# A change to a kernel

A Trainium2 kernel in raw Bass. Each change is traced through the code before it is run; then its result is given, and at the end why.

## The inputs

The reference program's inputs, by name, type and shape:

~~~text
x: float32 [8, 64, 224, 224]
L0_conv_W_id: float32 [64, 64, 3, 3]
L0_conv_b_id: float32 [64]
L0_conv_W_dl: float32 [64, 64]
L0_conv_b_dl: float32 [64]
L0_conv_W_al: float32 [64, 64]
L0_conv_b_al: float32 [64]
L0_conv_W1_low: float32 [4, 64]
L0_conv_W2_low: float32 [64, 4]
L0_conv_W_dh: float32 [192, 192]
L0_conv_b_dh: float32 [192]
L0_conv_W_ah: float32 [192, 192]
L0_conv_b_ah: float32 [192]
L0_conv_W1_high: float32 [12, 192]
L0_conv_W2_high: float32 [192, 12]
L0_conv_W_enc: float32 [64, 256, 3, 3]
L0_conv_b_enc: float32 [64]
~~~

## The kernel

This version passes the check below. Parts that the changes do not touch are left out, as marked.

~~~python
from collections import namedtuple
from contextlib import ExitStack
import numpy as np
import concourse.bass as bass
from concourse import mybir
ALU = mybir.AluOpType
ACT = mybir.ActivationFunctionType
AX = mybir.AxisListType
F32 = mybir.dt.float32
F16 = mybir.dt.float16
B, C, H, W = 8, 64, 224, 224
HW = H * W
G = 32
P = 128
HALF = H // 2
EPS = 1e-5
TAPS = 9
WP = W + 2
R = 8
NB = HALF // R
RH = R + 2
NT = 2 * W
XS = 3
NREC = HALF // 2
# ... lines 25 to 28 left out
LB = B - 1
# ... lines 30 to 32 left out
ER = 8
NE = H // ER
EH = ER + 2
CH = 4
NTILE = W // 4
NI = 6
NODES = [0.0, 0.75, -0.75, 1.5, -1.5]
STEP = 0.75
VW = NI * NTILE
MN = CH * NTILE
EN = ER * W // 2
D_EVEN_AT = 6952
SMALL_AT = 14136
KEPT = HALF - 7 * (1 + 2 + 4)
CG = 8
NGR = C // CG
HR = HALF
# ... lines 50 to 55 stand in the diff
          -0.8037387518059161, 0.49761866763201545, 0.02963552764599851, -0.07576571478927333]
MX = [0, 0, 6, 0, 0, 1, 1, 4, 5, 1, 3, 0, 0, 0, 3, 2]
MY = [0, 1, 0, 5, 2, 0, 2, 0, 0, 6, 0, 4, 6, 3, 5, 2]
NK = len(MX)
NF = 7
SUM_L = float(np.sum(DEC_LO) ** 3)
SUM_H = float(np.sum(DEC_LO) ** 2 * np.sum(DEC_HI))
NG = 2 * NF
# ... lines 64 to 68 left out
def input_transform():
    at = np.array([[p ** k for p in NODES] + [1.0 if k == 3 else 0.0] for k in range(4)])
# ... lines 71 to 77 left out
def constants():
# ... lines 79 to 92 left out
    fw = np.zeros((H, 2, NI, NTILE))
    bt = input_transform()
    for t in range(NTILE):
        for j in range(NI):
# ... lines 97 to 105 stand in the diff
    for p in range(P):
        for k, q in enumerate((p ^ 1, p ^ C, p ^ 1 ^ C)):
# ... lines 108 to 116 left out
    inside = np.zeros((6, 3, 2, NTILE), np.float16)
    for ky in range(3):
        for kind in range(3):
            if 0 <= ky - 1 + (0, 1, H - 1)[kind] < H:
                inside[3 + ky, kind, 0, 0] = 1.0
                inside[3 + ky, kind, 1, NTILE - 1] = 1.0
            else:
                inside[ky, kind] = -1.0
# ... lines 125 to 131 stand in the diff
        "ident": np.concatenate([np.eye(C), np.eye(C)], axis=0).astype(f),
        "pick": pick.astype(f),
        "dsum": dsum.astype(f),
        "inside": inside.reshape(6, 3 * 2 * NTILE),
# ... lines 136 to 142 stand in the diff
        def sem(stack, name):
            return stack.enter_context(nc.semaphore(name))
        ps = top.enter_context(nc.psum_tensor("ps", [P, 8, 512], F32))
        psum = [ps[:, i, :] for i in range(8)]
        partner = sb(top, "partner", [P, 3, P])
        mv_all = sb(top, "mv_all", [P, LB, 2])
        norm_all = sb(top, "norm_all", [P, B, 2])
        w_max = sb(top, "w_max", [P, 1])
        b_id = sb(top, "b_id", [P, 1])
        big = sb(top, "big", [P, 2 * ROWS])
        early, e_map = big[:, 0:2 * SX], big[:, 2 * SX:2 * ROWS]
        rows = [big[0:HALF, k * ROWS:k * ROWS + ROWS].rearrange("w (r s c) -> w r s c", r=HR, s=2) for k in range(2)]
        pool_of = sb(top, "pool_of", [P, C * W])
        e_max = sb(top, "e_max", [P, 4])
        einv = sb(top, "einv", [P, 1])
# ... lines 158 to 160 left out
        rows_out = [sem(top, f"rows_out{k}") for k in range(2)]
        step_in = [sem(top, f"step_in{k}") for k in range(2)]
        with ExitStack() as mid:
            images, ahead = main(nc, x, t, out, ps, psum, sb, sem, top, pool_of, early, e_map, partner, mv_all, norm_all, w_max, unit)
            shared = [sb(mid, f"shared{k}", [P, NI * 3 * C]) for k in range(2)]
            weff = [m[:, :].bitcast(F16).rearrange("p (s i y e) -> p s i y e", s=2, i=NI, y=3) for m in shared]
            late = 2 * SX + 4608
            u32 = big[:, late:late + 2 * NI * 3 * C].rearrange("p (s i y e) -> p s i y e", s=2, i=NI, y=3)
            late += 2 * NI * 3 * C
            b32, bn = [big[:, late + 4 * C * k:late + 4 * C * (k + 1)] for k in range(2)]
            late += 8 * C
            even = big[:, late:late + 4 * C].rearrange("p (k y e) -> p k y e", k=2, y=2)
            b16 = big[:, late:late + 2 * C].bitcast(F16)
            assert late + 4 * C <= ROWS
            xg = [pool_of[0:HALF, GS * g:GS * g + GS].rearrange("h (a c w) -> h a c w", a=2, c=CG) for g in range(NGR)]
            at = [0]
            def carve(lanes, n, dt, pattern, **sizes):
# ... lines 178 to 193 stand in the diff
            assert spot == D_EVEN_AT - 4 * MN and 3 * GS <= spot <= 4 * GS - 7 * C
            ab = carve(P, 4 * MN, F32, "p (k a n) -> p k a n", k=2, a=2)
            d_even = carve(P, 2 * EH * VW, F16, "p (b r s n) -> p b r s n", b=2, r=EH, s=2)
            bw = carve(P, 2 * C, F16, "p (i e) -> p i e", i=4)
            records7 = carve(P, NREC * 6, F32, "p (n k) -> p n k", k=6)
            assert at[0] <= SMALL_AT
            spare = [m[:, TAPS * C:2 * TAPS * C] for m in shared]
# ... lines 201 to 210 left out
            def spread_max(pe):
                pe.wait_ge(emax_part, 5)
                pe.matmul(psum[7][:, 0:P], emx[:, 5:6].broadcast_to((P, P)), partner[:, 0, :], start=True, stop=True).then_inc(emax_all, 1)
            link = Link(cleared, einv_ready, b32_in, act_rows, dve_rows, first_split, emx, emax_part, emax_all, spread_max, sx, stat_in, unit)
            with ExitStack() as pre:
# ... lines 216 to 219 left out
                placed = {"wa_high": spare[1][0:96, 0:6 * C].rearrange("p (g n) -> p g n", g=2),
                          "w2_high": spare[1][0:12, 6 * C:9 * C],
# ... lines 222 to 231 stand in the diff
                    first.sync(sp)
                    maps.sync(sp)
# ... lines 234 to 250 left out
                def _(pool):
                    first.gpsimd(pool)
                    maps.gpsimd(pool)
                    images.gpsimd(pool)
# ... lines 255 to 271 stand in the diff
        fh = sb(s1, "fh", [HALF, 2, NS1])
        records = sb(s1, "records", [HALF, C, 2, 6])
        w32 = shared[0][:, 0:TAPS * C].rearrange("p (t e) -> p t e", t=TAPS)
        wmx = sb(s1, "wmx", [P, 2])
        mhalf = sb(s1, "mhalf", [P, 1])
        lane_var = sb(s1, "lane_var", [P, 1])
# ... lines 278 to 283 stand in the diff
        z = sb(s1, "z", [12, 2])
        sg = sb(s1, "sg", [96, 3])
# ... lines 286 to 291 left out
        at = [2 * C]
# ... lines 293 to 307 left out
        group_in = [sem(top, f"group_in{i}") for i in range(NGR)]
        w_in = sem(top, "w_in")
# ... lines 310 to 315 stand in the diff
        wmax_part = sem(top, "wmax_part")
# ... lines 317 to 325 left out
        row_ready = sem(top, "row_ready")
        normal = sem(top, "normal")
        dch = sem(top, "dch")
        t_done = sem(top, "t_done")
        s_ready = sem(top, "s_ready")
# ... lines 331 to 338 left out
        rows_first = sem(top, "rows_first")
# ... lines 340 to 361 left out
        FIRST = 24
        after = {"mean": 3, "variance": 9, "project": 15, "weigh": 23, "squeeze": 29, "excite": 33, "bias": 39,
                 "weights0": 45, "weights1": 49, "weights2": 53, "weights3": 57}
        stage_at = {n: s for s, n in after.items()}
        small, low_bank = psum[7], psum[6]
        def sync(sp):
            def load(k):
                wc, g = k // NGR, k % NGR
# ... lines 370 to 373 left out
            def write(k):
                wc, hh = part(k)
                sp.wait_ge(act_rows, scalar_rows(C * k + C))
                sp.wait_ge(dve_rows, vector_rows(C * k + C))
# ... lines 378 to 387 stand in the diff
            for s in range(2):
                sp.dma_start(w32[C * s:C * s + C, :, :], t["w_id"]).then_inc(w_in, 16)
                sp.dma_start(b_id[C * s:C * s + C, :], t["b_id"]).then_inc(w_in, 16)
            sp.dma_start(partner[:, :, :], t["partner"]).then_inc(consts_in, 16)
            for n in names:
                sp.dma_start(c3[n][(slice(None),) * len(t[n].shape)], t[n]).then_inc(consts_in, 16)
            for k in range(NGR, 2 * NGR):
# ... lines 395 to 397 left out
                sp.wait_ge(product, C + CG * g + CG)
                sp.wait_ge(measured, g + 1)
# ... lines 400 to 416 stand in the diff
                                 x[1, :, s * HALF + k * CR // 2:s * HALF + (k + 1) * CR // 2, :].rearrange("c h w -> c (h w)"))                      .then_inc(stat_in[k], 16)
            sp.wait_ge(ends_set, 1)
            for k in range(2):
# ... lines 420 to 433 stand in the diff
                for j in js:
                    for wc in range(2):
                        mm = pe.matmul(low_bank[:, j * NG:j * NG + NG], u_sum[:, wc, 2 * j:2 * j + 2, :].rearrange("w u c -> w (u c)"),
                                       c3["gw"][:, wc, :], start=(wc == 0), stop=(wc == 1))
                return mm
            def mean():
# ... lines 440 to 442 left out
                pe.matmul(small[:, 0:C], ones[:, :], mv[:, :, 0], start=True, stop=True).then_inc(mean_done, 1)
            def variance():
                pe.wait_ge(dev_ready, 1)
                pe.matmul(small[:, C:2 * C], ones[:, :], dev[:, 0, :], start=True, stop=True).then_inc(var_done, 1)
# ... lines 447 to 451 left out
            def weigh():
                pe.wait_ge(s_ready, 1)
# ... lines 454 to 459 left out
                mm.then_inc(y_done, 1)
# ... lines 461 to 513 left out
            for k in range(4):
                wc, hh = part(k)
                first = 0 if hh == 0 else N0
                width = N0 if hh == 0 else NS1 - N0
                length = HR + NF if hh == 0 else HR
                for c in range(C):
# ... lines 520 to 522 left out
                    elif n == 2 or hh == 0 and c % CG == 0:
                        pe.wait_ge(group_in[g], 32 * wc + 32)
# ... lines 525 to 536 left out
                    far_out = last_rows(psum[bank][0:HALF, :], 0, length)
                    pe.matmul(far_out, xg[g][:, far, c % CG, :], last_rows(fh[:, far, :], first, length),
# ... lines 539 to 545 stand in the diff
        def scalar(act):
# ... lines 547 to 558 left out
            def bias():
# ... lines 560 to 564 left out
                for j, kx, v in ((0, 0, -1.0), (3, 2, -64 / 27)):
                    for n in range(2):
# ... lines 567 to 579 stand in the diff
                        bank, _ = place(n)
                        act.wait_ge(product, n + 1)
                        length = HR + NF if hh == 0 else HR
                        ps = psum[bank][0:HALF, 0:2 * length].rearrange("w (s r) -> w s r", s=2)
# ... lines 584 to 587 left out
                    if k == LAST:
                        if c + 1 == after["excite"]:
                            excite()
# ... lines 591 to 597 stand in the diff
                        if c in (48, 52):
                            split_hi((c - 48) // 4)
            act.wait_ge(b32_in, 32)
        def vector(dve):
            count = [0]
            def step(ins):
                count[0] += 1
                ins.then_inc(dch, 1)
                dve.wait_ge(dch, count[0])
            def spread(pairs):
                return pairs.unsqueeze(2).broadcast_to((P, G, 2))
            def measure(k, c):
                wc, g = k // NGR, k % NGR
                if c == 0:
                    dve.wait_ge(group_in[g], 32 * wc + 32)
# ... lines 613 to 617 left out
            def aggregate(c):
                if c % CG == 0:
                    dve.wait_ge(measured, NGR + c // CG + 1)
                dve.bn_aggr(mv[:, c, :], records[:, c, :, :].rearrange("p a b -> p (a b)")).then_inc(aggregated, 1)
            gm = gmean.rearrange("p g a -> p (g a)")
            def mean():
# ... lines 624 to 629 stand in the diff
                dve.tensor_tensor(dev[:, 0, :], dev[:, 0, :], mv[:, :, 1], ALU.add).then_inc(dev_ready, 1)
                step(dve.tensor_tensor_reduce(masked[:, 0, :], gm, c3["ident"][:, :], -1.0, 0.0, ALU.mult, ALU.add,
                                              neg_m[:, 0:1]))
            def variance():
# ... lines 634 to 636 left out
                dve.tensor_tensor_reduce(masked[:, 1, :], gvar.rearrange("p g a -> p (g a)"), c3["ident"][:, :],
                                         1.0, 0.0, ALU.mult, ALU.add, lane_var[:, 0:1]).then_inc(var_ready, 1)
            def second_project():
# ... lines 640 to 658 left out
                ins.then_inc(s_ready, 1)
# ... lines 660 to 665 left out
            def weigh():
                dve.wait_ge(y_done, 1)
                for g in range(3):
                    m = C if g == 0 else 96
                    step(dve.tensor_tensor_reduce(junk[0:m, g, :], low_bank[0:m, 200 + NK * g:200 + NK * g + NK],
                                                  c3["pick"][0:m, g, :], 1.0, 0.0, ALU.mult, ALU.add,
                                                  yd[0:m, g:g + 1]))
# ... lines 673 to 680 stand in the diff
                dve.tensor_scalar(z[0:12, 1:2], low_bank[0:12, 257:258], 0.0, None, ALU.max).then_inc(z_ready, 1)
            def excite():
                dve.memset(inside[:, :, :, :], 0.0).then_inc(ends_set, 1)
            def bias():
# ... lines 685 to 694 left out
            def weights(k, part):
                sw, n = k // 2, k % 2
# ... lines 697 to 701 left out
                def node(i, w, p):
                    step(dve.scalar_tensor_tensor(u32[:, sw, i, ys, :], g[:, :, 1, :], p, w, ALU.mult, ALU.add))
# ... lines 704 to 710 stand in the diff
                if part == 1:
                    step(dve.scalar_tensor_tensor(q, g[:, :, 2, :], far * far, u32[:, sw, 0, ys, :], ALU.mult, ALU.add))
# ... lines 713 to 725 left out
            step(dve.memset(yd[:, :], 0.0))
# ... lines 727 to 733 stand in the diff
                                      apply_absolute_value=True).then_inc(wmax_part, 1)
# ... lines 735 to 738 left out
                for c in range(C):
                    n = C * k + c
                    if by_vector(n):
                        bank, _ = place(n)
                        dve.wait_ge(product, n + 1)
                        length = HR + NF if hh == 0 else HR
                        ps = psum[bank][0:HALF, 0:2 * length].rearrange("w (s r) -> w s r", s=2)
# ... lines 746 to 770 left out
            dve.reciprocal(einv[:, :], emx[:, 6:7]).then_inc(einv_ready, 1)
        def gpsimd(pool):
            pool.wait_ge(wmax_part, 1)
            pool.partition_all_reduce(wmx[:, 1:2], wmx[:, 0:1], P, bass.bass_isa.ReduceOp.max).then_inc(wmax_all, 1)
# ... lines 775 to 790 stand in the diff
                pool.wait_ge(s_high, 2 + u)
                pool.tensor_tensor(s_hl[u][:, :, :, 1, :].rearrange("w h r e -> w (h r) e"),
                                   s_in[u].rearrange("w h r e -> w (h r) e"),
                                   s_hl[u][:, :, :, 0, :].rearrange("w h r e -> w (h r) e"), ALU.subtract).then_inc(first_split, 1)
# ... lines 795 to 801 stand in the diff
        CHR, CHN = CR // 2, 2 * NCH
# ... lines 803 to 807 left out
        bias_summed = sem(top, "bias_summed")
# ... lines 809 to 815 stand in the diff
        gen_done = sem(top, "gen_done")
        hi_done = sem(top, "hi_done")
        lo_done = sem(top, "lo_done")
        carried = sem(top, "carried")
        conv_done = sem(top, "conv_done")
# ... lines 821 to 831 left out
        FIRST = EH - 1
# ... lines 833 to 839 left out
        def fresh(step):
# ... lines 841 to 846 stand in the diff
        def rows_of(u):
            return CH - 1 if u == NU - 1 else CH
# ... lines 849 to 855 left out
        LATE = (ROWS - 2 * SX) // EN
# ... lines 857 to 868 stand in the diff
                if k >= 4:
                    sp.wait_ge(stat_used, k - 3)
                j, c = k // CHN, k % CHN
                for s in range(2):
                    sp.dma_start(sx[k % 4][C * s:C * s + C, :],
                                 x[j + 1, :, s * HALF + c * CHR:s * HALF + c * CHR + CHR, :].rearrange("c h w -> c (h w)"))\
# ... lines 875 to 882 stand in the diff
            sp.wait_ge(dve_rows, 3 * C // 2)
# ... lines 884 to 899 left out
        def tensor(pe):
            def gen(tile, lhs):
                k = tile if tile < FIRST else (tile - FIRST) % ER
                if tile in (0, 1, 1 + CH):
                    pe.wait_ge(first_split, 1 + (tile + CH - 1) // CH)
# ... lines 905 to 907 left out
                if k >= 3:
                    pe.wait_ge(lo_done, tile - 2)
                elif k == 2 and tile >= FIRST + ER:
# ... lines 911 to 929 stand in the diff
                o = o.rearrange("p (r t) -> p r t", t=NTILE)
                column = slice(0, 0) if i in (1, 2) else slice(NTILE - 1, NTILE) if v else slice(0, 1)
# ... lines 932 to 934 left out
                for n, (a, b, kind, cols) in enumerate(parts):
                    m = inside[:, kind:kind + 1, v, cols].broadcast_to((P, b - a, cols.stop - cols.start))
                    mm = pe.matmul(o[:, a:b, cols], bw[:, j, :], m, start=False, stop=(n == len(parts) - 1))
                return mm
            def conv(step, bank, pair):
                n = step % 2
                for place, i in enumerate(pair):
                    o = [psum[bank][C * s:C * s + C, MN * place:MN * place + MN] for s in range(2)]
                    pieces = [(a, b, sw, ky) for a, b in ((0, 0), (0, 1), (1, 0)) for sw in range(2) for ky in range(3)]
# ... lines 944 to 964 left out
            for step in range(NE):
                for k in range(fresh(step)):
                    if step == 0 and k == 4:
# ... lines 968 to 970 left out
                        mm.then_inc(bias_summed, 1)
# ... lines 972 to 975 left out
                pe.wait_ge(lo_done, FIRST + ER * step - (step == NE - 1))
# ... lines 977 to 986 left out
                if fresh(step):
                    pe.wait_ge(lo_done, tile_of(step, 6))
# ... lines 989 to 996 left out
            ahead.conv_rest(pe)
        def scalar(act):
# ... lines 999 to 1005 stand in the diff
                act.copy(s_hl[u % 2][:, :, :, 0, :].rearrange("w h r e -> w (h r) e"),
                         s_in[u % 2].rearrange("w h r e -> w (h r) e")).then_inc(s_high, 1)
            def put(step):
# ... lines 1009 to 1012 left out
                for k in range(4):
                    ins = act.activation(o[:, k, :], z_of(step)[:, k, :], ACT.Identity, scale=e_max[:, k:k + 1], bias=b_id[:, 0:1])
                ins.then_inc(map_done, 1)
# ... lines 1016 to 1022 stand in the diff
                    act.wait_ge(leaky_done, step)
# ... lines 1024 to 1030 left out
            def copy_second(step):
# ... lines 1032 to 1036 left out
                act.activation(ab[:, 1, :, :], ps[:, 5:7, MN:2 * MN], ACT.Identity, bias=shift[:, 0:1]).then_inc(second_copied, 1)
            def high_weights(g):
                act.activation(of_nodes(weff[0], g), of_nodes(u32, g), ACT.Identity, scale=einv[:, 0:1]).then_inc(weights_high, 1)
            def full_weights(g):
                act.activation(of_nodes(u32, g), of_nodes(u32, g), ACT.Identity, scale=einv[:, 0:1]).then_inc(weights_full, 1)
            def bias():
# ... lines 1043 to 1045 left out
                act.activation(bn[0:38, :], b32[0:38, :], ACT.Identity, scale=einv[0:38, 0:1]).then_inc(bias_high, 1)
# ... lines 1047 to 1064 left out
            for step in range(NE):
# ... lines 1066 to 1086 left out
                if step + 1 < NE:
                    act.wait_ge(lo_done, FIRST + ER * step)
# ... lines 1089 to 1096 left out
                if step == 0:
                    split_hi(5)
                    for k in range(4):
                        act.activation(e_max[:, k:k + 1], emx[:, 6:7], ACT.Copy, scale=0.01 * STEP ** k).then_inc(e_max_set, 1)
# ... lines 1101 to 1108 left out
            act.wait_ge(map_done, NE)
        def vector(dve):
# ... lines 1111 to 1118 stand in the diff
                    return
                if i == 0 and k % CHN == 0 and k:
# ... lines 1121 to 1124 left out
                if i == 1:
                    ins.then_inc(stat_used, 1)
                    if k % CHN == CHN - 1:
                        dve.wait_ge(stat_used, k + 1)
                        dve.bn_aggr(mv_all[:, k // CHN, :], records[:, :, :].rearrange("p a b -> p (a b)")).then_inc(aggregated, 1)
# ... lines 1130 to 1134 left out
            def outer(step):
# ... lines 1136 to 1139 left out
                dve.tensor_tensor(z[:, 3, :], psum[4][:, MN:2 * MN], z[:, 3, :], ALU.add).then_inc(z_done, 1)
# ... lines 1141 to 1173 left out
                    stat(now)
                    now += 1
# ... lines 1176 to 1189 stand in the diff
                pool.tensor_tensor(of_nodes(weff[1], g), of_nodes(u32, g), of_nodes(weff[0], g), ALU.subtract).then_inc(weights_low, 1)
            def split_lo(u):
                pool.wait_ge(s_high, u - 1)
                pool.tensor_tensor(s_hl[u % 2][:, :, :, 1, :].rearrange("w h r e -> w (h r) e"),
                                   s_in[u % 2].rearrange("w h r e -> w (h r) e"),
                                   s_hl[u % 2][:, :, :, 0, :].rearrange("w h r e -> w (h r) e"), ALU.subtract).then_inc(s_split, 1)
            def inner(step):
                pool.wait_ge(ab_done, step + 1)
# ... lines 1198 to 1204 stand in the diff
                pool.tensor_tensor(z[:, 0, :], ab[:, 0, 0, :], ab[:, 0, 1, :], ALU.add)
# ... lines 1206 to 1209 left out
            def both_rows(step):
                pool.wait_ge(map_done, step + 1)
                if step % NB in MINIMAL:
                    rows = e_map[:, step * EN:(step + 1) * EN].rearrange("p (g q w) -> p g q w", g=2, q=2)
                    pool.tensor_tensor(rows[:, :, 1, :], rows[:, :, 1, :], rows[:, :, 0, :], ALU.add).then_inc(map_summed, 1)
            def leaky(step):
# ... lines 1216 to 1229 stand in the diff
            pool.wait_ge(bias_high, 1)
            pool.tensor_tensor(bw[32:38, :, :].rearrange("p i e -> p (i e)"), bn[32:38, :], b16[32:38, :], ALU.subtract).then_inc(bias_ready, 1)
# ... lines 1232 to 1268 left out
        def carve(n):
            late[0] += n
            return tail[:, late[0] - n:late[0]]
# ... lines 1272 to 1288 left out
        sums = pooled(AT_S, 2 * CH * W)
# ... lines 1290 to 1304 left out
        small = [SMALL_AT]
# ... lines 1306 to 1354 left out
        up, dn = slice(0, C), slice(C, P)
# ... lines 1356 to 1550 left out
        def product(pe, i, s, v, rows_of, bank, last):
            for kx in range(3):
                for h, u in ((0, 0), (1, 0), (0, 1)):
                    for r in range(2):
                        lanes = slice(C * r, C * r + C)
                        for k in range(2):
                            mm = pe.matmul(psum[bank + r][C * k:C * k + C, 0:NT], wt[i % 2][lanes, h, s, kx, :],
                                           v[u][lanes, rows_of(k), kx:kx + W], start=False, stop=last and kx == 2 and u == 1, skip_group_check=True)
            return mm
# ... lines 1560 to 1794 left out
        ahead = Ahead(load=load, weights_load=weights_load, dummies=dummies, pads=pads, norms=norms, spread=spread, build=build,
                      normed=lambda act: act.wait_ge(normed, 1), high=high, full=full, split=split, edges=edges, root=root_of, partners=partners,
                      sets=sets, spread_rows=spread_rows, clear=clear, first_seed=first_seed, conv_first=conv_first, conv_rest=conv_rest)
# ... lines 1798 to 1812 left out
        b_id=a["b_id"].reshape(C, 1),
# ... lines 1814 to 1835 left out
~~~

## The check

Each version is built for the chip and then run in the instruction-level simulator with its race detector on. The run must end, and the outputs must be finite and agree with the reference within bounds. A version can fail by a data race, a semaphore race, a deadlock, NaN or inf, wrong values, a read of memory that it has not written, or a refusal by the build. The simulator fills memory that was never written with NaN and refuses most reads of bytes that still belong to an earlier tile. The race detector takes semaphore waits and drains, with what follows from them, as order. Queue order serves between TensorE's matmuls and transposes, except in the row-tile case below; on another engine it does not order a compute instruction's write after an earlier compute instruction's read, whatever the distance. It also counts as data races, when nothing orders them, two engines on one PSUM bank and 32-partition quadrant, reads included; two matmuls from different row tiles of one tiling mode into one bank and quadrant; and two Pool instructions in which different Q7 cores both read or both write the same 16 partitions, the cores being counted from each operand's start partition. A wait on an engine's compute instruction covers its earlier compute instructions. Most reads of SBUF or PSUM bytes last written under another tensor's name are refused, padding included.

## Change 1, to the kernel above

~~~diff
--- before.py
+++ after.py
@@ -50,6 +50,9 @@
 GS = 2 * CG * HALF
 SX = CR * W
 ROWS = HR * P
+BLK = 56
+LANES = 64 + BLK
+HT = NTILE // 2
 DEC_LO = [-0.07576571478927333, -0.02963552764599851, 0.49761866763201545, 0.8037387518059161,
           0.29785779560527736, -0.09921954357684722, -0.012603967262037833, 0.0322231006040427]
 DEC_HI = [-0.0322231006040427, -0.012603967262037833, 0.09921954357684722, 0.29785779560527736,
@@ -97,9 +100,12 @@
             if 0 <= 4 * t - 1 + j < W:
                 fw[:, 0, :, t] += low[4 * t - 1 + j][:, None] * bt[:, j]
                 fw[:, 1, :, t] += high[4 * t - 1 + j][:, None] * bt[:, j]
-    fw = fw.reshape(H, 2 * VW)
-    fw_hi = fw.astype(np.float16)
-    fw_lo = (fw - fw_hi.astype(np.float64)).astype(np.float16)
+    fw = fw.reshape(H, 2 * NI, 2, HT).transpose(0, 2, 1, 3).reshape(H, 2 * VW)
+    blocks = np.zeros((2, BLK + 1, 2, 2 * VW))
+    blocks[:, :BLK] = np.roll(fw, 4, axis=0).reshape(2, 2, BLK, 2 * VW).transpose(1, 2, 0, 3)
+    blocks[0, BLK] = fw.sum(axis=0)
+    fw_hi = blocks.astype(np.float16)
+    fw_lo = (blocks - fw_hi.astype(np.float64)).astype(np.float16)
     total = moved.sum(axis=0)
     of_mean = np.outer(total, total).reshape(1, NG * NG).repeat(C, axis=0)
     partner = np.zeros((P, 3, P))
@@ -125,7 +131,7 @@
     f = np.float32
     return {
         "fh": fh.reshape(2, HALF, NS1).transpose(1, 0, 2).astype(f),
-        "fw": np.stack([fw_hi, fw_lo], 1).reshape(2, HALF, 2, 2 * VW).transpose(1, 0, 2, 3),
+        "fw": np.stack([fw_hi, fw_lo], 3),
         "gw": moved.reshape(2, HALF, NG).transpose(1, 0, 2).astype(f),
         "of_mean": of_mean.astype(f),
         "partner": partner.astype(f),
@@ -136,7 +142,7 @@
     }
 def conv_preact(nc, t, out):
     x = t["x"]
-    scratch = nc.dram_tensor("row_filtered", (2, HALF, H, P), F32, kind="Internal").ap()
+    scratch = nc.dram_tensor("row_filtered", (2, 2, BLK + 1, H, P), F32, kind="Internal").ap()
     with ExitStack() as top:
         def sb(stack, name, shape, dt=F32):
             return stack.enter_context(nc.sbuf_tensor(name, shape, dt))
@@ -178,16 +184,16 @@
                 v = pool_of[0:lanes, at[0]:at[0] + n]
                 at[0] += n
                 return (v if dt is F32 else v.bitcast(dt)).rearrange(pattern, **sizes)
-            s_in = [carve(HALF, 2 * CH * P, F32, "w (h r e) -> w h r e", h=2, r=CH) for k in range(2)]
+            s_in = [carve(LANES, 2 * CH * P, F32, "w (h r e) -> w h r e", h=2, r=CH) for k in range(2)]
             scale_row = carve(P, C, F32, "p c -> p c")
-            bias_row = carve(P, 2 * C, F32, "p (s c) -> p s c", s=2)
-            halo_hl = carve(HALF, 2 * P, F16, "w (h k e) -> w h k e", h=2, k=2)
+            at[0] += 2 * C
+            halo_hl = carve(LANES, 2 * P, F16, "w (h k e) -> w h k e", h=2, k=2)
             assert at[0] <= 2 * GS
-            fw = carve(HALF, 2 * 2 * VW, F16, "w (h b n) -> w h b n", h=2, b=2)
+            fw = carve(P, 2 * 2 * VW, F16, "w (h b n) -> w h b n", h=2, b=2)
             assert at[0] <= 3 * GS
-            s_hl = [carve(HALF, 2 * CH * P, F16, "w (h r k e) -> w h r k e", h=2, r=CH, k=2) for k in range(2)]
+            s_hl = [carve(LANES, 2 * CH * P, F16, "w (h r k e) -> w h r k e", h=2, r=CH, k=2) for k in range(2)]
             in_second = at[0] - 2 * CH * P
-            halo = pool_of[0:HALF, in_second:in_second + 2 * P].rearrange("w (h r e) -> w h r e", h=2, r=1)
+            halo = pool_of[0:LANES, in_second:in_second + 2 * P].rearrange("w (h r e) -> w h r e", h=2, r=1)
             assert in_second + 2 * P <= 3 * GS <= at[0]
             inside = carve(P, 3 * NTILE, F16, "p (a b n) -> p a b n", a=3, b=2)
             spot = at[0]
@@ -222,10 +228,10 @@
                           "ident": spare[0][:, 0:C], "wd_low": spare[0][0:C, C:2 * C]}
                 c3 = {n: placed[n] if n in placed else sb(pre, n, list(t[n].shape)) for n in names}
                 first = before_maps(nc, x, t, scratch, psum, sb, sem, rows, rows_out, step_in, xg, pool_of, spot, u_sum, mv, names, c3, partner, fw, halo, s_in,
-                                    s_hl, halo_hl, shared, spare, w_max, b_id, scale_row, bias_row, norm_all, u32, b32, even,
+                                    s_hl, halo_hl, shared, spare, w_max, b_id, scale_row, norm_all, u32, b32, even,
                                     inside, e_max, einv, top, d_even, bw, link)
             maps = encoder(nc, x, t, scratch, rows[1], rows_out, step_in, ps, psum, sb, sem, top, weff, u32, b32, bn, b16, shift, inside, e_max, einv, b_id, early,
-                           e_map, mv_all, fw, s_in, s_hl, halo_hl, d_even, ab, bw, records7, scale_row, bias_row, ahead, link)
+                           e_map, mv_all, fw, s_in, s_hl, halo_hl, d_even, ab, bw, records7, scale_row, ahead, link)
             with nc.Block() as block:
                 @block.sync
                 def _(sp):
@@ -255,17 +261,15 @@
 def scaled_rows(engine, v, scale_row):
     if v.shape[2] in (1, CH):
         vs = v.rearrange("w h r (s c) -> w (h r s) c", s=2)
-        return engine.tensor_tensor(vs, vs, scale_row[0:HALF, :].unsqueeze(1).broadcast_to(tuple(vs.shape)), ALU.mult)
+        return engine.tensor_tensor(vs, vs, scale_row[0:LANES, :].unsqueeze(1).broadcast_to(tuple(vs.shape)), ALU.mult)
     vs = v.rearrange("w h r (s c) -> w h (r s) c", s=2)
-    return engine.tensor_tensor(vs, vs, scale_row[0:HALF, :].unsqueeze(1).unsqueeze(1).broadcast_to(tuple(vs.shape)), ALU.mult)
-def shifted_rows(engine, v, bias_row):
-    bias = bias_row[0:HALF, :, :].rearrange("w s c -> w (s c)").unsqueeze(1)
-    if v.shape[2] in (1, CH):
-        vb = v.rearrange("w h r e -> w (h r) e")
-        return engine.tensor_tensor(vb, vb, bias.broadcast_to(tuple(vb.shape)), ALU.add)
-    return engine.tensor_tensor(v, v, bias.unsqueeze(1).broadcast_to(tuple(v.shape)), ALU.add)
+    return engine.tensor_tensor(vs, vs, scale_row[0:LANES, :].unsqueeze(1).unsqueeze(1).broadcast_to(tuple(vs.shape)), ALU.mult)
+def pieces(wc):
+    return ((2 * wc, 0, 4, 52), (2 * wc + 1, 52, 0, BLK), ((2 * wc + 2) % 4, 52 + BLK, 0, 4))
+def block_rows(scratch, g, n, r, count):
+    return scratch[:, g, 0:n, r:r + count, :].rearrange("h p r e -> p h (r e)")
 def before_maps(nc, x, t, scratch, psum, sb, sem, rows, rows_out, step_in, xg, pool_of, spot, u_sum, mv, names, c3, partner, fw, halo, s_in,
-                s_hl, halo_hl, shared, spare, w_max, b_id, scale_row, bias_row, norm_all, u32, b32, even, inside, e_max, einv,
+                s_hl, halo_hl, shared, spare, w_max, b_id, scale_row, norm_all, u32, b32, even, inside, e_max, einv,
                 top, d_even, bw, link):
     cleared, einv_ready, b32_in, act_rows, dve_rows, first_split, emx, emax_part, emax_all, _, sx, stat_in, unit = link
     with ExitStack() as s1:
@@ -278,6 +282,7 @@
         root = sb(s1, "root", [P, 1])
         newt = sb(s1, "newt", [P, 2])
         neg_m = sb(s1, "neg_m", [P, 1])
+        level = sb(s1, "level", [1, 2, C])
         yd = sb(s1, "yd", [96, 3])
         yb = sb(s1, "yb", [96, 3])
         y = sb(s1, "y", [96, 3])
@@ -310,6 +315,8 @@
         consts_in = sem(top, "consts_in")
         fw_in = sem(top, "fw_in")
         first_in = sem(top, "first_in")
+        level_set = sem(top, "level_set")
+        level_out = sem(top, "level_out")
         product = sem(top, "product")
         measured = sem(top, "measured")
         aggregated = sem(top, "aggregated")
@@ -378,10 +385,12 @@
                 first = 0
                 if k == 2:
                     first = FIRST
-                    sp.dma_start(scratch[wc, :, 0:FIRST, :].rearrange("w r e -> w (r e)"),
-                                 rows[hh][:, 0:FIRST, :, :].rearrange("w r s c -> w (r s c)")).then_inc(rows_first, 16)
-                sp.dma_start(scratch[wc, :, HR * hh + first:HR * hh + HR, :].rearrange("w r e -> w (r e)"),
-                             rows[hh][:, first:HR, :, :].rearrange("w r s c -> w (r s c)")).then_inc(rows_out[hh], 16)
+                    for j, w, p, n in pieces(wc):
+                        sp.dma_start(scratch[j // 2, j % 2, p:p + n, 0:FIRST, :].rearrange("w r e -> w (r e)"),
+                                     rows[hh][w:w + n, 0:FIRST, :, :].rearrange("w r s c -> w (r s c)")).then_inc(rows_first, 16)
+                for j, w, p, n in pieces(wc):
+                    sp.dma_start(scratch[j // 2, j % 2, p:p + n, HR * hh + first:HR * hh + HR, :].rearrange("w r e -> w (r e)"),
+                                 rows[hh][w:w + n, first:HR, :, :].rearrange("w r s c -> w (r s c)")).then_inc(rows_out[hh], 16)
             sp.dma_start(fh[:, :, :], t["fh"]).then_inc(fh_in, 16)
             for k in range(NGR):
                 load(k)
@@ -400,17 +409,21 @@
                 load(k)
             write(1)
             write(2)
+            sp.wait_ge(level_set, 2)
+            for h in range(2):
+                sp.dma_start(scratch[h, 0, BLK:BLK + 1, :, :], level.rearrange("a s c -> a (s c)").unsqueeze(1).broadcast_to((1, H, P))).then_inc(level_out, 16)
             sp.wait_ge(product, LAST * C + 3 * CG)
             sp.wait_ge(measured, 2 * NGR)
-            sp.wait_ge(rows_out[0], 16)
-            sp.wait_ge(rows_first, 16)
-            for wc in range(2):
-                sp.dma_start(halo[:, wc, :, :], scratch[wc, :, 0:1, :]).then_inc(first_in, 16)
+            sp.wait_ge(rows_out[0], 48)
+            sp.wait_ge(rows_first, 48)
+            sp.wait_ge(level_out, 32)
+            for g, n in ((0, BLK + 1), (1, BLK)):
+                lanes = slice(64 * g, 64 * g + n)
+                sp.dma_start(halo[lanes, :, 0, :], block_rows(scratch, g, n, 0, 1)).then_inc(first_in, 16)
                 for u in range(2):
-                    sp.dma_start(s_in[u][:, wc, :, :].rearrange("w r e -> w (r e)"),
-                                 scratch[wc, :, CH * u + 1:CH * u + CH + 1, :].rearrange("w r e -> w (r e)")).then_inc(first_in, 16)
-            sp.dma_start(fw, t["fw"]).then_inc(fw_in, 16)
-            sp.wait_ge(rows_out[0], 32)
+                    sp.dma_start(s_in[u][lanes, :, :, :].rearrange("w h r e -> w h (r e)"), block_rows(scratch, g, n, CH * u + 1, CH)).then_inc(first_in, 16)
+                sp.dma_start(fw[lanes, :, :, :], t["fw"][g, 0:n]).then_inc(fw_in, 16)
+            sp.wait_ge(rows_out[0], 96)
             for k in range(4):
                 for s in range(2):
                     sp.dma_start(sx[k][C * s:C * s + C, :],
@@ -420,14 +433,13 @@
                 sp.dma_start(inside[32 * k:32 * k + 6, :, :, :].rearrange("p a b c -> p (a b c)"), t["inside"]).then_inc(inside_in, 16)
             sp.wait_ge(brow_ready, 4)
             sp.wait_ge(ends_ready, 4)
-            sp.wait_ge(rows_out[0], 32)
+            sp.wait_ge(rows_out[0], 96)
             for lane in (0, 32):
                 sp.dma_start(b32[lane:lane + 6, :], brow.rearrange("a k y i e -> a (k y) (i e)")).then_inc(b32_in, 16)
             for u in range(2):
                 sp.wait_ge(first_split, 2 + u)
-                for wc in range(2):
-                    sp.dma_start(s_in[u][:, wc, :, :].rearrange("w r e -> w (r e)"),
-                                 scratch[wc, :, CH * (u + 2) + 1:CH * (u + 3) + 1, :].rearrange("w r e -> w (r e)"))\
+                for g, n in ((0, BLK + 1), (1, BLK)):
+                    sp.dma_start(s_in[u][64 * g:64 * g + n, :, :, :].rearrange("w h r e -> w h (r e)"), block_rows(scratch, g, n, CH * (u + 2) + 1, CH))\
                       .then_inc(step_in[u], 16)
         def tensor(pe):
             def project(js):
@@ -539,7 +551,7 @@
                               start=False, stop=True).then_inc(product, 1)
                     if k == LAST and c in stage_at:
                         stages[stage_at[c]]()
-            pe.wait_ge(fw_in, 16)
+            pe.wait_ge(fw_in, 32)
             pe.wait_ge(inside_in, 32)
             pe.wait_ge(act_rows, scalar_rows(4 * C - 2))
             pe.wait_ge(dve_rows, vector_rows(4 * C - 2))
@@ -567,13 +579,13 @@
                         g = psum[6 + n][0:1, 0:CUT[n + 1] - CUT[n]].rearrange("p (y x e) -> p y x e", x=3, e=C)
                         act.activation(brow[:, 1, 2 * n:2 + n, j, :], g[:, :, kx, :], ACT.Copy, scale=v).then_inc(ends_ready, 1)
             def split_hi(u):
-                act.wait_ge(normal, 4 + 2 * u)
+                act.wait_ge(normal, 2 + u)
                 act.copy(s_hl[u][:, :, :, 0, :].rearrange("w h r e -> w (h r) e"),
                          s_in[u].rearrange("w h r e -> w (h r) e")).then_inc(s_high, 1)
             for k in range(4):
                 wc, hh = part(k)
                 if k >= 2:
-                    act.wait_ge(rows_out[hh], 16)
+                    act.wait_ge(rows_out[hh], 48)
                 for c in range(C):
                     n = C * k + c
                     if not by_vector(n):
@@ -591,7 +603,7 @@
                         if c == after["bias"] + 1:
                             bias()
                         if c == 44:
-                            act.wait_ge(normal, 2)
+                            act.wait_ge(normal, 1)
                             act.copy(halo_hl[:, :, 0, :], halo[:, :, 0, :]).then_inc(s_high, 1)
                         if c == 52:
                             act.wait_ge(first_split, 1)
@@ -624,6 +636,8 @@
                 dve.wait_ge(mean_done, 1)
                 step(dve.tensor_reduce(pair[:, 0, :], small[:, 0:C].rearrange("p (g a) -> p g a", a=2), AX.X, ALU.add))
                 step(dve.tensor_scalar(gmean[:, :, :], spread(pair[:, 0, :]), 0.5 / HALF, None, ALU.mult))
+                for k, total in enumerate((SUM_L, SUM_H)):
+                    dve.tensor_scalar(level[:, k, :], gm[0:1, :], -total, None, ALU.mult).then_inc(level_set, 1)
                 dve.wait_ge(aggregated, C)
                 step(dve.tensor_tensor(dev[:, 1, :], mv[:, :, 0], gm[0:HALF, :], ALU.subtract))
                 step(dve.tensor_tensor(dev[:, 0, :], dev[:, 1, :], dev[:, 1, :], ALU.mult))
@@ -673,8 +687,6 @@
                 dve.tensor_tensor(y[:, :], yd[:, :], yb[:, :], ALU.add).then_inc(y_ready, 1)
                 dve.wait_ge(spread_done, 1)
                 dve.tensor_copy(scale_row[:, :], small[:, 2 * C:3 * C]).then_inc(row_ready, 1)
-                dve.tensor_scalar(bias_row[:, 0, :], small[:, 3 * C:4 * C], SUM_L, None, ALU.mult).then_inc(row_ready, 1)
-                dve.tensor_scalar(bias_row[:, 1, :], small[:, 3 * C:4 * C], SUM_H, None, ALU.mult).then_inc(row_ready, 1)
             def squeeze():
                 dve.wait_ge(z_done, 1)
                 dve.tensor_scalar(z[0:4, 0:1], low_bank[0:4, 256:257], 0.0, None, ALU.max).then_inc(z_ready, 1)
@@ -704,7 +716,7 @@
                 if part == 0:
                     dve.wait_ge(e_done, 2 + k)
                     dve.wait_ge(emx_set, 1)
-                    dve.wait_ge(rows_out[0], 32)
+                    dve.wait_ge(rows_out[0], 96)
                     dve.tensor_reduce(emx[:, k:k + 1], v, AX.X, ALU.max, apply_absolute_value=True).then_inc(emax_part, 1)
                     step(dve.tensor_copy(u32[:, sw, 0, ys, :], g[:, :, 0, :]))
                     step(dve.scalar_tensor_tensor(s, g[:, :, 2, :], near * near, u32[:, sw, 0, ys, :], ALU.mult, ALU.add))
@@ -727,7 +739,7 @@
             for k in range(4):
                 wc, hh = part(k)
                 if k >= 2:
-                    dve.wait_ge(rows_out[hh], 16)
+                    dve.wait_ge(rows_out[hh], 48)
                 if k == 1:
                     dve.wait_ge(w_in, 64)
                     dve.tensor_reduce(wmx[:, 0:1], w32[:, :, :].rearrange("p a b -> p (a b)"), AX.X, ALU.max,
@@ -775,16 +787,12 @@
             pool.wait_ge(dch, 1)
             pool.wait_ge(var_ready, 1)
             pool.tensor_tensor(root[:, :], lane_var[:, :], mhalf[:, :], ALU.pow).then_inc(root_ready, 1)
-            pool.wait_ge(row_ready, 3)
+            pool.wait_ge(row_ready, 1)
             pool.wait_ge(first_in, 96)
             scaled_rows(pool, halo, scale_row).then_inc(normal, 1)
-            pool.wait_ge(normal, 1)
-            shifted_rows(pool, halo, bias_row).then_inc(normal, 1)
             for u in range(2):
                 scaled_rows(pool, s_in[u], scale_row).then_inc(normal, 1)
-                pool.wait_ge(normal, 3 + 2 * u)
-                shifted_rows(pool, s_in[u], bias_row).then_inc(normal, 1)
-            pool.wait_ge(normal, 6)
+            pool.wait_ge(normal, 3)
             pool.wait_ge(s_high, 1)
             pool.tensor_tensor(halo_hl[:, :, 1, :], halo[:, :, 0, :], halo_hl[:, :, 0, :], ALU.subtract).then_inc(first_split, 1)
             for u in range(2):
@@ -795,7 +803,7 @@
         return Programs(sync, tensor, scalar, vector, gpsimd)
 def encoder(nc, x, t, scratch, rows_last, rows_out, step_in, ps, psum, sb, sem, top, weff, u32, b32, bn, b16, shift, inside, e_max, einv, b_id, early, e_map,
             mv_all,
-            fw, s_in, s_hl, halo_hl, d_even, ab, bw, records, scale_row, bias_row, ahead, link):
+            fw, s_in, s_hl, halo_hl, d_even, ab, bw, records, scale_row, ahead, link):
     cleared, einv_ready, b32_in, act_rows, dve_rows, first_split, emx, _, _, spread_max, sx, stat_in, unit = link
     with ExitStack() as s4:
         d = [d_even, sb(s4, "d_odd", [P, 2, EH, 2, VW], F16)]
@@ -809,7 +817,6 @@
         shift_set = sem(top, "shift_set")
         e_max_set = sem(top, "e_max_set")
         bias_ready = sem(top, "bias_ready")
-        normal = sem(top, "normal4")
         s_ready = sem(top, "s_ready4")
         s_high = sem(top, "s_high")
         s_split = sem(top, "s_split")
@@ -841,6 +848,10 @@
             return 0 if step == NE - 1 else ER - 1 if step == NE - 2 else ER
         def tile_of(step, k):
             return FIRST + ER * step + k
+        def in_halves(v):
+            return v.rearrange("p s (i b t) -> p b (s i) t", b=2, t=HT)
+        def of_banks(q):
+            return ps[:, q:q + 2, 0:VW].rearrange("p b (m t) -> p b m t", t=HT)
         def banks_of(tile):
             k = tile if tile < FIRST else (tile - FIRST) % ER
             return (0, 2, 5)[k % 3]
@@ -857,12 +868,11 @@
         def sync(sp):
             def load(u):
                 if u == HALF // CH - 1:
-                    sp.wait_ge(rows_out[1], 80)
+                    sp.wait_ge(rows_out[1], 240)
                 sp.wait_ge(s_split, u - 3)
-                for wc in range(2):
-                    sp.dma_start(s_in[u % 2][:, wc, 0:rows_of(u), :].rearrange("w r e -> w (r e)"),
-                                 scratch[wc, :, CH * u + 1:CH * u + 1 + rows_of(u), :].rearrange("w r e -> w (r e)"))\
-                      .then_inc(step_in[u % 2], 16)
+                for g, n in ((0, BLK + 1), (1, BLK)):
+                    sp.dma_start(s_in[u % 2][64 * g:64 * g + n, :, 0:rows_of(u), :].rearrange("w h r e -> w h (r e)"),
+                                 block_rows(scratch, g, n, CH * u + 1, rows_of(u))).then_inc(step_in[u % 2], 16)
             def load_stats(k):
                 if k >= NCK:
                     return
@@ -875,8 +885,9 @@
                       .then_inc(stat_in[k % 4], 16)
             def write(k):
                 r = HR // 4 * k
-                sp.dma_start(scratch[1, :, HR + r:HR + r + HR // 4, :].rearrange("w r e -> w (r e)"),
-                             rows_last[:, r:r + HR // 4, :, :].rearrange("w r s c -> w (r s c)")).then_inc(rows_out[1], 16)
+                for j, w, p, n in pieces(1):
+                    sp.dma_start(scratch[j // 2, j % 2, p:p + n, HR + r:HR + r + HR // 4, :].rearrange("w r e -> w (r e)"),
+                                 rows_last[w:w + n, r:r + HR // 4, :, :].rearrange("w r s c -> w (r s c)")).then_inc(rows_out[1], 16)
             for u in (4, 5):
                 load(u)
             sp.wait_ge(act_rows, 5 * C // 2)
@@ -911,19 +922,21 @@
                     pe.wait_ge(ab_done, (tile - FIRST) // ER)
                 elif tile >= FIRST:
                     pe.wait_ge(lo_done, tile - 1)
-                for sw in range(2):
-                    def tiles(v):
-                        return v.rearrange("p (i t) -> p i t", i=NI)
-                    def both(v):
-                        return tiles(v)[:, :, 2:NTILE].rearrange("p i (h t) -> p i h t", h=2)[:, :, :, 13:27]
-                    o = psum[banks_of(tile) + sw][:, 0:VW]
-                    for k, (a, b) in enumerate(((0, 0), (0, 1), (1, 0))):
-                        v = fw[:, 1, b, sw * VW:sw * VW + VW]
-                        pe.matmul(tiles(o)[:, :, 15:NTILE], lhs[:, 1, a, :], tiles(v)[:, :, 15:NTILE], start=(k == 0), stop=False)
-                    for k, (a, b) in enumerate(((0, 0), (0, 1), (1, 0))):
-                        v = fw[:, 0, b, sw * VW:sw * VW + VW]
-                        pe.matmul(tiles(o)[:, :, 0:15], lhs[:, 0, a, :], tiles(v)[:, :, 0:15], start=False, stop=False)
-                        mm = pe.matmul(both(o), lhs[:, 0, a, :], both(v), start=False, stop=(k == 2))
+                q = banks_of(tile)
+                up, down = slice(0, BLK + 1), slice(64, LANES)
+                def product(lanes, h, k, half, first, count, start, stop):
+                    a, b = ((0, 0), (0, 1), (1, 0))[k]
+                    o, v = [m.rearrange("p (m t) -> p m t", t=HT)[:, :, first:first + count]
+                            for m in (psum[q + half][:, 0:VW], fw[lanes, h, b, half * VW:half * VW + VW])]
+                    return pe.matmul(o, lhs[lanes, h, a, :], v, start=start, stop=stop)
+                for k in range(3):
+                    product(down, 0, k, 0, 0, HT, k == 0, False)
+                    product(up, 1, k, 1, 0, HT // 2, k == 0, False)
+                    product(up, 0, k, 1, HT // 2, HT // 2, False, False)
+                for k in range(3):
+                    product(up, 0, k, 0, 0, HT // 2, False, k == 2)
+                    product(down, 1, k, 1, 0, HT, False, k == 2)
+                    mm = product(up, 1, k, 0, HT // 2, HT // 2, False, k == 2)
                 mm.then_inc(gen_done, 1)
             def add_bias(o, i, row):
                 j, v = (0, 1, 2, None, None, 3)[i], 1 if i == NI - 1 else 0
@@ -999,7 +1012,7 @@
             def hi(tile, slot, r):
                 act.wait_ge(gen_done, tile + 1)
                 q = banks_of(tile)
-                act.copy(d[slot][:, 0, r, :, :], ps[:, q:q + 2, 0:VW]).then_inc(hi_done, 1)
+                act.copy(in_halves(d[slot][:, 0, r, :, :]), of_banks(q)).then_inc(hi_done, 1)
             def split_hi(u):
                 act.wait_ge(s_ready, u - 1)
                 act.wait_ge(gen_done, CH * (u - 1) + 1)
@@ -1016,7 +1029,7 @@
             def scale(step):
                 act.wait_ge(ab_done, step + 1)
                 if step == LATE - 4:
-                    act.wait_ge(rows_out[1], 80)
+                    act.wait_ge(rows_out[1], 240)
                 if step == NE - 3:
                     act.wait_ge(stat_used, NCK)
                 if step:
@@ -1111,8 +1124,7 @@
             def lo(tile, slot, r):
                 dve.wait_ge(hi_done, tile + 1)
                 q = banks_of(tile)
-                dve.tensor_tensor(d[slot][:, 1, r, :, :], ps[:, q:q + 2, 0:VW], d[slot][:, 0, r, :, :], ALU.subtract)\
-                   .then_inc(lo_done, 1)
+                dve.tensor_tensor(in_halves(d[slot][:, 1, r, :, :]), of_banks(q), in_halves(d[slot][:, 0, r, :, :]), ALU.subtract).then_inc(lo_done, 1)
             def stat(j):
                 k, i = j // 2, j % 2
                 if k >= NCK:
@@ -1176,14 +1188,10 @@
             ahead.split(dve, 1)
             outer(NE - 1)
         def gpsimd(pool):
-            def normal_rows(u, halves=(0, 1)):
+            def normal_rows(u):
                 v = s_in[u % 2][:, :, 0:rows_of(u), :]
-                if 0 in halves:
-                    pool.wait_ge(step_in[u % 2], 32 * (u // 2))
-                    scaled_rows(pool, v, scale_row).then_inc(normal, 1)
-                if 1 in halves:
-                    pool.wait_ge(normal, u - 1)
-                    shifted_rows(pool, v, bias_row).then_inc(s_ready, 1)
+                pool.wait_ge(step_in[u % 2], 32 * (u // 2))
+                scaled_rows(pool, v, scale_row).then_inc(s_ready, 1)
             def low_weights(g):
                 pool.wait_ge(weights_high, g + 1)
                 pool.wait_ge(weights_full, g + 1)
@@ -1198,7 +1206,7 @@
                 if step:
                     pool.wait_ge(leaky_done, step)
                 if step == LATE - 3:
-                    pool.wait_ge(rows_out[1], 80)
+                    pool.wait_ge(rows_out[1], 240)
                 if step == NE - 2:
                     pool.wait_ge(stat_used, NCK)
                 z, side = z_of(step), side_of(step)
@@ -1216,14 +1224,13 @@
                 pool.wait_ge(pos_done, step + 1)
                 pool.tensor_tensor(z_of(step), z_of(step), side_of(step), ALU.add).then_inc(leaky_done, 1)
             normal_rows(2)
-            normal_rows(3, (0,))
+            normal_rows(3)
             pool.wait_ge(gen_done, 1)
             pool.wait_ge(b32_in, 32)
             for a in range(2):
                 pool.memset(d[0][:, a, 0, :, :], 0.0).then_inc(cleared, 1)
             pool.memset(bw[:, :, :], 0.0).then_inc(cleared, 1)
             split_lo(2)
-            normal_rows(3, (1,))
             split_lo(3)
             low_weights(0)
             pool.wait_ge(weights_low, 1)
~~~

### Trace

1. The diff, in order.
- Constants: `BLK = 56`, `LANES = 120`, `HT = 28`; `fw` becomes blocks of 57 rows, row 56 of group 0 holding `fw.sum(axis=0)`, shape (2, 57, 2, 2, 672).
- `scratch` becomes (2, 2, 57, 224, 128).
- `s_in`, `halo_hl`, `s_hl`, `halo` go from 112 to 120 lanes, `fw` to 128; `bias_row` is dropped, its columns skipped.
- `scaled_rows` covers `0:LANES`; `shifted_rows` goes; `pieces` and `block_rows` are new.
- New tensor `level`, semaphores `level_set`, `level_out`.
- `write`: three DMAs where one stood; waits on `rows_out`, `rows_first` tripled.
- Loads of `halo`, `s_in`, `fw`: two lane groups; `fw_in` wait 32.
- `normal` waits halved; `row_ready` wait 1; `normal4` removed.
- `gen`: six products per pair of `k` loops on lanes `up` and `down`; `hi` and `lo` use `in_halves`, `of_banks`.
- `normal_rows` is one instruction, incrementing `s_ready`.

2. Do the writes fill `scratch`? `pieces(0)` = (0, 0, 4, 52), (1, 52, 0, 56), (2, 108, 0, 4). `pieces(1)` = (2, 0, 4, 52), (3, 52, 0, 56), (0, 108, 0, 4). Block 0 gets lanes 4:56 and 0:4, block 1 lanes 0:56, block 2 lanes 0:4 and 4:56, block 3 lanes 0:56. Sources 0:52, 52:108, 108:112 cover 112 partitions. Lane 56 of blocks [h, 0] comes from `level`. Lane 56 of [h, 1] is never written, and `block_rows` with `n = BLK` for `g = 1` stops at 55. The roll by 4 puts w = 220..223 in lanes 0:4 of block 0, as `pieces(1)` does. Every byte the loads name has a writer.

3. Do the DMA counts match? Each old increment of 16 in `write` becomes 48. `rows_out[0]`: 16→48, 32→96. `rows_out[1]`: one write plus four quarter writes, 5 × 48 = 240, the new constant. `rows_first` 48. `first_in`: per `g` one halo and two `s_in` loads, 6 × 16 = 96, equal to the unchanged `pool.wait_ge(first_in, 96)`. `fw_in` 2 × 16 = 32. `step_in` still gains 32 per load. `sp.wait_ge(rows_out[0], 48)` follows `write(2)`, whose three DMAs also raise `rows_out[0]`; their issue needs `act_rows` of k = 2, and the scalar engine waits `rows_out[hh], 48` before k = 2, so 48 is reached earlier by the first write alone. All counts agree.

4. `level`. The vector engine writes `level[:, k, :]` from `gm[0:1, :]` right after `step(dve.tensor_scalar(gmean...))`, whose `dch` wait orders the read. `sp.wait_ge(level_set, 2)` precedes the two DMAs, and `sp.wait_ge(level_out, 32)` precedes the loads of lane 56. A source may repeat in a DMA; the destinations differ by `h`. Can the new wait stall? `mean` runs at c = 3 of `k == LAST`; the next printed wait on this queue is `product >= LAST * C + 3 * CG`, later than that stage, and `write(2)` is already issued. The waits inside `mean` on the tensor side are left out.

5. `normal` counts. Pool increments: halo 1, `s_in[0]` 2, `s_in[1]` 3. The halo copy waits 1, `split_hi(0)` 2, `split_hi(1)` 3, Pool itself 3. `row_ready` now has one printed increment and a wait of 1. In the encoder `split_hi(u)` waits `s_ready >= u - 1`: u = 2 gives 1, u = 3 gives 2, one increment per `normal_rows`. The removed waits `normal, u - 1` guarded only `shifted_rows`.

6. Which lanes do the loads write? `lanes = slice(64 * g, 64 * g + n)`: g = 0 gives 0:57, g = 1 gives 64:120. Lanes 57..63 of `halo`, `s_in[0]`, `s_in[1]` are written by no load. Which lanes are read? `scaled_rows(pool, halo, scale_row)` takes the whole view, 0:120, and so do the scalings of `s_in[u]`, `act.copy(halo_hl[:, :, 0, :], halo[:, :, 0, :])` and both splits. So lanes 57..63 are read with whatever stood there before.

7. What stood there? All of these are views of `pool_of`. `s_in` lies at columns 0:1024 and 1024:2048. `scale_row` takes 2048:2112, the skip ends at 2240, `halo_hl` at 2496, `fw` (4 × 336 = 1344) at 3840, `s_hl` at 3840:4864 and 4864:5888, `halo` at 4864:5120. With `GS = 1792`, these columns belong to `xg[0]` (0:1792), `xg[1]` (1792:3584) and `xg[2]` (3584:5376), defined on `pool_of[0:HALF, ...]`, lanes 0:112. The group loads (destination lines left out, read in full by `xg[g][:, far, c % CG, :]`) fill lanes 57..63 with fp32 values of `x`, under the name `pool_of`. The stale lanes are therefore written memory of the same tensor and finite as fp32. Lanes 112..119 are new to these views, and the g = 1 load writes them before `first_in` reaches 96.

8. Can the stale lanes turn non-finite? They are scaled in place and never reloaded: `s_in[u % 2]` is multiplied by `scale_row` once per u. `HALF // CH - 1 = 27` is the middle; u runs to 55, so each buffer is scaled 28 times. `scale_row` is a copy of `small[:, 2 * C:3 * C]`, the normalising factor; its computation is left out. For a factor near 1 the power 28 stays small; with |x| near 5, fp16 overflow in `act.copy` to `s_hl` needs a factor above about 1.4 (1.4^28 ≈ 12,000). Even then `gen` reads only `lhs[up]` (0:57) and `lhs[down]` (64:120), so lanes 57..63 reach no matmul. An inf on the way is possible only with such a factor, which the printed lines do not show. The earlier owners of the stale lanes are ordered by `product >= LAST * C + 3 * CG` and `measured >= 2 * NGR`, then `first_in`, which Pool waits on.

9. PSUM in `gen`. `up` starts at partition 0 with 57 rows, `down` at 64 with 56 rows: two row tiles of one tiling mode. The outputs span all 128 partitions. Bank q (half 0) receives `product(down, 0, k, 0, 0, HT, k == 0, False)` for k = 0..2 in the first loop, then `product(up, 0, k, 0, 0, HT // 2, False, k == 2)` and `product(up, 1, k, 0, HT // 2, HT // 2, False, k == 2)` in the second. Bank q+1 receives `up` products in the first loop, then `product(down, 1, k, 1, 0, HT, ...)`. For tile 0, q = 0: bank 0 is written from row tile 64 and then from row tile 0, columns t = 0:28 of each of 12 groups being common to both.

10. Is that pair ordered? Between the two loops no wait, drain or increment is printed; the only increment is `mm.then_inc(gen_done, 1)` on the last matmul. The interleaving keeps neighbours in different banks, but distance in the queue is not order: the check accepts queue order on TensorE except between different row tiles of one tiling mode in one bank and quadrant, and the Trainium skill, "PSUM — Partial Sum Buffer", states that different row tiles may not use one bank at once and that software must synchronise them. The passing `product` in the later stage avoids this by `psum[bank + r]`, one bank per row tile. The old `gen` used 112 rows from partition 0 throughout. One doubt remains: the intervening `up` matmuls share a row tile with the later `up` write, yet nothing links them to the `down` write of bank q by a semaphore. The conflict stands on the first call of `gen`.

11. Remaining places. Start flags: the first matmul of each bank has `start` at k = 0, later ones overwrite or add by column, so sums form properly. `in_halves` and `of_banks` both give (128, 2, 12, 28). `level` adds 512 bytes.

12. Weighing. Counts, coverage and stale lanes close. The overflow of step 8 is only possible and would come late. The unordered writes from row tiles 64 and 0 into banks q and q+1 occur at tile 0 on every schedule, so a data race on PSUM is expected first.

Verdict before the run: it fails with a data race (chance of passing: 27 in 100).

### Result

The version failed with a data race.

~~~text
PsumBankConflict: PSUM bank conflict (core 0): PE WRITE(ps) and the earlier PE WRITE(ps) both use PSUM bank 0, partitions 0-31, and nothing orders them: the earlier instruction is PE instruction #586 and engine PE is only synchronized with PE instructions through #575. PSUM collision: two Tensor Engine matmuls from different row tiles (stationary operands at SBUF partitions 64 and 0, tiling mode 64x128) write the same PSUM bank quadrant (partitions 0-127 and 0-127) without ordering. The PE array runs different row tiles of one tiling mode concurrently; on trn2 this is NRT error 1004 (PSUM_COLLISION) at 4 or more fp32 columns per matmul and silently wrong sums at 1-2 columns.
Prior Instruction I-2819 :  PE Matmult out=[dt.float32@ps_set:[[4096, 128], [1, 336]]] in=[dt.float16@pool_of_set+1840000:[[28672, 56], [1, 336]], dt.float16@pool_of_set+1839616:[[28672, 56], [1, 128]]] start_tensor_calc=False stop_tensor_calc=False tile_size=(64, 128) tile_position=(64, 0) 
Current Instruction I-2822 :  PE Matmult out=[dt.float32@ps_set:[[4096, 128], [28, 12], [1, 14]]] in=[dt.float16@pool_of_set+4992:[[28672, 57], [28, 12], [1, 14]], dt.float16@pool_of_set+4480:[[28672, 57], [1, 128]]] start_tensor_calc=False stop_tensor_calc=False tile_size=(64, 128) tile_position=(0, 0) 
~~~

## Trying a fix

Steps 9 and 10 found it: I-2819 is the last `down` product into bank 0 (56 rows at partition 64), I-2822 the first `up` product there (57 rows at partition 0). A repair that keeps both row tiles in these banks must order both banks' handovers; one completion wait between `gen`'s loops does.

~~~diff
--- before.py
+++ after.py
@@ -822,4 +822,5 @@
         s_split = sem(top, "s_split")
         gen_done = sem(top, "gen_done")
+        crossed = sem(top, "gen_crossed")
         hi_done = sem(top, "hi_done")
         lo_done = sem(top, "lo_done")
@@ -933,5 +934,7 @@
                     product(down, 0, k, 0, 0, HT, k == 0, False)
                     product(up, 1, k, 1, 0, HT // 2, k == 0, False)
-                    product(up, 0, k, 1, HT // 2, HT // 2, False, False)
+                    mm = product(up, 0, k, 1, HT // 2, HT // 2, False, False)
+                mm.then_inc(crossed, 1)
+                pe.wait_ge(crossed, tile + 1)
                 for k in range(3):
                     product(up, 0, k, 0, 0, HT // 2, False, k == 2)
~~~

The increment sits on the first loop's last matmul and its wait covers the earlier ones, so both banks change row tile in order; inside each loop the row tiles use different banks. `gen_done` already counts one per tile, so `tile + 1` should fit. The cost is one more semaphore and one more wait per tile. Left-out matmuls at partition 64 near `gen`, or an order that the removed `normal` waits gave, could still show; both look less likely than a pass. Chance of passing: 77 in 100.

The patched version stopped with an error in the simulator.

~~~text
RuntimeError: I-2831: start=False matmul into ps outside an open accumulation group in that PSUM bank (none started, already stopped, or the data belongs to another group): missing start=True?
~~~

### A second try, on top of the first

The bank conflict is gone: the run now passes I-2822, which is likely the new wait, and another fault shows that the first one hid. Counting on from there, the second loop's nine products are I-2823 to I-2831. At k = 2, I-2829 is `product(up, 0, k, 0, 0, HT // 2, False, k == 2)`, which closes the accumulation group of bank q. I-2831 is `product(up, 1, k, 0, HT // 2, HT // 2, False, k == 2)`, into the same bank with `start=False`, so it meets a closed group. Its columns differ, but the old `gen` also gave one stop per bank, on its last matmul. The repair leaves bank q's stop to that last product alone. Bank q+1 has one stop already, on its last `down` product, so no other line of `gen` needs mending.

~~~diff
--- before.py
+++ after.py
@@ -938,5 +938,5 @@
                 pe.wait_ge(crossed, tile + 1)
                 for k in range(3):
-                    product(up, 0, k, 0, 0, HT // 2, False, k == 2)
+                    product(up, 0, k, 0, 0, HT // 2, False, False)
                     product(down, 1, k, 1, 0, HT, False, k == 2)
                     mm = product(up, 1, k, 0, HT // 2, HT // 2, False, k == 2)
~~~

Each bank now opens once, at its first product, and closes once, at its last, with every product between inside the open group. Flags and sums stay as they were: `stop` clears nothing, and each column still gets its products from `up` and `down`. The whole encoder after tile 0 is untried, so left-out matmuls from other row tiles, a missing order on Pool or an error in the `level` row may still show; the printed lines speak against each. Chance of passing: 80 in 100.

The patched version passed the check.

The pass confirms that the completion wait between the loops and one `stop` per bank satisfy the check together; the patched version was not run on a chip. The wait cures the ordering fault for banks q and q+1 and keeps the split into `up` and `down`. It gives up overlap between the two loops of each tile. The first patch did not pass alone, and the second was not run without it; the printed lines show no other place to mend. The second try says that flags and sums stay as they were; one `stop` flag changed, while the start flags and the sums did not.

## Why change 1 failed

The deciding rule is the check's: queue order serves between TensorE's matmuls and transposes, except between two matmuls from different row tiles of one tiling mode into one bank and quadrant. The old `gen` took all 112 rows from partition 0, one row tile, so queue order sufficed.

The second fault falls under a simulator rule: among matmuls without `skip_group_check=True`, one with `start=False` needs an open accumulation group in its bank, and a `stop` on a matmul over all 128 partitions, on any columns of the bank, closes that group. The changed `stop` flag orders nothing.

A chip is exposed to the first fault as well: the Trainium skill, "PSUM — Partial Sum Buffer", reports error 1004 for such writes when they overlap; whether this pair overlaps there is not run. The same page gives `last_mm` no observable effect on hardware, so the second fault concerns the check's group tracking.

The trace in hindsight. Steps 9 and 10 decided it. The doubt in step 10 is settled: intervening `up` matmuls give no order. Step 11 weighed the start flags but not the stops, and so missed that bank q was closed before its last product; the verdict stands.

Step 8's "each buffer is scaled 28 times" holds on a recount: once in the first stage, then 27 times for u from 2 to 55. The range of u and the size of the factor rested on left-out lines, as did step 7's group loads.

Two sentences are false as worded, and neither changes the verdict. Step 7 places all the listed columns in `xg[0]` to `xg[2]`, but columns 5376:5888 of `s_hl[1]` lie in `xg[3]`. Step 10 says the interleaving keeps neighbours in different banks; consecutive `up` products share a bank. The patched version leaves lanes 57..63 as they were and passes, so no inf was reported.

To carry over. When a change splits a contraction over operands in different row tiles, as here at partitions 0 and 64, list per PSUM bank and quadrant which row tile writes it, and look for a semaphore wait or a drain that orders the two writes wherever that row tile changes. Alternating banks in the queue is not order. In the same list, check that `stop` stands only on the last matmul of each bank's group, whatever columns it writes.
